# A change to a kernel

A Trainium2 kernel in raw Bass. Each change is traced through the code before it is run; then its result is given, and at the end why.

## The inputs

The reference program's inputs, by name, type and shape:

~~~text
x: float32 [100000, 32]
src: int32 [25000]
dst: int32 [25000]
edge_type_86: int32 [25000]
L1_gnn_theta: float32 [5]
L2_gnn_weight: float32 [16, 32, 32]
L2_gnn_w_comp: float32 [86, 16]
L2_gnn_self_loop_weight: float32 [32, 32]
L2_gnn_A1_w: float32 [32, 32]
L2_gnn_A1_b: float32 [32]
L2_gnn_A2_w: float32 [32, 32]
L2_gnn_A2_b: float32 [32]
L2_gnn_rel_emb: float32 [86, 32]
~~~

## The kernel

This version passes the check below. Parts that the changes do not touch are left out, as marked.

~~~python
import concourse.bass as bass
from concourse import mybir
from contextlib import ExitStack
N = 100000
E = 25000
D = 32
NREL, NBAS = 86, 16
L1_STEPS, L3_STEPS = 4, 10
ALPHA = 0.1
EPS = 1e-5
P = 128
EC = -(-E // P)
EW = EC * D
NCOL = -(-N // P)
NPAD = P * NCOL
PADNODE = NPAD - 1
FAR = 1.0e6
MAGIC = 12582912.0
PAYLOAD = D + 4 + 4 + 1
LAST_ROWS = E - (P - 1) * EC
DCH = 39
DCHUNKS = 20
DROWS = DCH * DCHUNKS
TAIL_P, TAIL_C = 32, 5
assert P * DROWS + TAIL_P * TAIL_C == N
UNROLL = 4
def build(nc, x, src, dst, etype, theta, w_basis, w_comp, w_self, a1t, a1b, a2t, a2b, rel, out):
    f32, f16, i32 = mybir.dt.float32, mybir.dt.float16, mybir.dt.int32
    ALU, ACT, AX = mybir.AluOpType, mybir.ActivationFunctionType, mybir.AxisListType
    V, S, T, G = nc.vector, nc.scalar, nc.tensor, nc.gpsimd
    rec_dram = nc.dram_tensor("node_records", (NPAD, 4), f32, kind="Internal").ap()
    pay_dram = nc.dram_tensor("payload_by_src", (P * EC, PAYLOAD), f32, kind="Internal").ap()
    u1_dram = nc.dram_tensor("l1_rows", (P * EC, D), f32, kind="Internal").ap()
    x2_dram = nc.dram_tensor("x2_rows", (P * EC, D), f32, kind="Internal").ap()
    h2_dram = nc.dram_tensor("h2_rows", (P * EC, D), f32, kind="Internal").ap()
    u3_dram = nc.dram_tensor("l3_rows", (P * EC, D), f32, kind="Internal").ap()
    ctx = ExitStack()
    with ctx:
        def sb(name, cols, dt=f32, parts=P):
            return ctx.enter_context(nc.sbuf_tensor(name, [parts, cols], dt))
        def sem(name):
            return ctx.enter_context(nc.semaphore(name))
        pay = sb("pay", EC * PAYLOAD)
        mf = sb("mf", 2 * EW + 4 * D)
        xd_t = sb("xd", EW)
        xs_t = sb("xs", EW)
        z_t = sb("z", EW)
        out_t = sb("outs", EW)
        def rows(ap):
            return ap.rearrange("p (c f) -> p c f", f=D)
        PAY = pay[:].rearrange("p (c w) -> p c w", w=PAYLOAD)
        M_f, F_f = mf[:, 0:EW], mf[:, EW:2 * EW]
        M, F = rows(M_f), rows(F_f)
        XY = mf[:].rearrange("p (c w) -> p c w", w=2 * D)
        XD, XS, Z, OUT = rows(xd_t[:]), rows(xs_t[:]), rows(z_t[:]), rows(out_t[:])
        U_f = pay[:, 0:EW]
        U = rows(U_f)
# ... lines 58 to 61 left out
        def col(n):
            return c[n][:, 0:EC]
        icols = {n: sb("i_" + n, EC, i32) for n in ["src", "dst", "et", "rank", "srcX", "dstX", "outD", "outS"]}
        icols["srcS"] = icols["src"]
        icols["l1"] = icols["rank"]
        icols["l3"] = icols["et"]
        iota_c = sb("iota_c", NCOL, f16)
        iota_p = sb("iota_p", P, f16)
        iota_r = sb("iota_r", NREL)
        ident = sb("ident", P)
        ident16 = sb("ident16", P, f16)
        upper = sb("upper", P)
        lower = sb("lower", P)
        wcarry = sb("wcarry", P)
# ... lines 76 to 78 left out
        RC = NBAS + 3 * D
# ... lines 80 to 82 left out
        small = sb("small", 4)
        last_row = sb("last_row", D)
        idle = sb("idle", 3)
# ... lines 86 to 88 left out
        ONEHOT_W = P + NCOL
        def onehot(b):
            o = b * ONEHOT_W
            return h16[:, o:o + P], h16[:, o + P:o + P + NCOL]
# ... lines 93 to 99 left out
        REC = rec_sb.rearrange("p (c w) -> p c w", w=4)
# ... lines 101 to 104 left out
        DW = DCH * D
# ... lines 106 to 108 left out
        dst1 = [mf[:, b * DCH:(b + 1) * DCH] for b in range(2)]
        dst2 = [mf[:, (2 + b) * DCH:(3 + b) * DCH] for b in range(2)]
        dst3 = [mf[:, (4 + b) * DCH:(5 + b) * DCH] for b in range(2)]
        oh = [pay[:, b * NREL:(b + 1) * NREL] for b in range(4)]
        o1 = 4 * NREL
        xyt = [pay[0:2 * D, o1 + b * P:o1 + (b + 1) * P] for b in range(4)]
        o2 = o1 + 4 * P
# ... lines 116 to 124 left out
        ps = [ctx.enter_context(nc.psum_tensor(f"ps{k}", [P, 1024], f32)) for k in range(4)]
        hist = [ps[0], ps[1]]
        R = ps[0]
        LK = [ps[1], ps[2]]
        KR = [LK[b][:, NCOL:NCOL + P] for b in range(2)]
        TP = [ps[3][:, 512 * b:512 * b + 64].bitcast(f16) for b in range(2)]
        MISC = ps[3][:, 768:768 + P]
        CAR = ps[3][:, 768 + P:768 + P + D]
# ... lines 133 to 136 left out
        SEMS = """padded edges_in weights_in pool_filled pool_consts dve_setup dve
# ... lines 138 to 142 left out
            keys_in keys_out carry_in carry_out carry1_in carry1_out carry3_in carry3_out
            u1_ready u1_stored m1_in l1_chain s2_ready s2_stored s_final
            h2src_in x2dst_in l2_oh l2_xin l2_xy l2_tr l2_tc l2_mm l2_cs l2_prod l2_done l2_scored gate_in gate_out
            turn1 turn3 u3_ready u3_stored m3_in l3_chain d_final outs_scattered outd_scattered""".split()
        s = {n: sem(n) for n in SEMS}
        block = ctx.enter_context(nc.Block())
        class Chain:
            def __init__(self, eng, sm, base=0, loop=None, per=0):
                self.eng, self.sm, self.n, self.base, self.loop, self.per = eng, sm, 0, base, loop, per
            def at(self, n):
                v = self.base + n
                return v if self.loop is None else self.loop * self.per + v
            def __call__(self, ins):
                self.n += 1
                ins.then_inc(self.sm, 1)
                self.eng.wait_ge(self.sm, self.at(self.n))
            def many(self, inss):
                for ins in inss:
                    self.n += 1
                    ins.then_inc(self.sm, 1)
                self.eng.wait_ge(self.sm, self.at(self.n))
        def bc(ap, n=D):
            return ap.unsqueeze(2).to_broadcast([ap.shape[0], ap.shape[1], n])
        def bf(ap, n=EC):
            return ap.unsqueeze(1).to_broadcast([ap.shape[0], n, ap.shape[1]])
        @block.sync
        def _(sp):
            for tile, arr in ((icols["src"], src), (icols["dst"], dst), (icols["et"], etype)):
                sp.wait_ge(s["padded"], 1)
                full = P - 16
                sp.dma_start(tile[0:full, :], arr[0:full * EC].rearrange("(p c) -> p c", c=EC)).then_inc(s["edges_in"], 16)
                sp.dma_start(tile[full:P - 1, :],
                             arr[full * EC:(P - 1) * EC].rearrange("(p c) -> p c", c=EC)).then_inc(s["edges_in"], 16)
                sp.dma_start(tile[P - 1:P, 0:LAST_ROWS],
                             arr[(P - 1) * EC:E].rearrange("(p c) -> p c", p=1)).then_inc(s["edges_in"], 16)
            sp.wait_ge(s["dve_setup"], 1)
            sp.dma_start(w_sb[:], w_basis.rearrange("i b o -> i (b o)")).then_inc(s["weights_in"], 16)
            sp.dma_start(rw_sb[:, 0:NBAS], w_comp).then_inc(s["weights_in"], 16)
            sp.dma_start(rw_sb[:, NBAS:NBAS + D], rel).then_inc(s["weights_in"], 16)
            sp.dma_start(rw_sb[:, NBAS + D:NBAS + 2 * D],
                         a1b.unsqueeze(0).to_broadcast([NREL, D])).then_inc(s["weights_in"], 16)
            sp.dma_start(b2_sb[:], a2b.unsqueeze(0).to_broadcast([NREL, D])).then_inc(s["weights_in"], 16)
            sp.dma_start(rxy_sb[0:D, NBAS + D:NBAS + 2 * D], a1t).then_inc(s["weights_in"], 16)
            sp.dma_start(rxy_sb[0:D, NBAS + 2 * D:RC], w_self).then_inc(s["weights_in"], 16)
            sp.dma_start(rxy_sb[D:2 * D, NBAS:NBAS + D], a2t).then_inc(s["weights_in"], 16)
            sp.dma_start(theta_sb[:], theta.unsqueeze(0).to_broadcast([P, L1_STEPS + 1])).then_inc(s["weights_in"], 16)
            sp.wait_ge(s["rec_ready"], 1)
            sp.dma_start(rec_dram.rearrange("(p c) w -> p (c w)", p=P), rec_sb).then_inc(s["rec_stored"], 16)
            sp.wait_ge(s["payload_out"], 16 * EC)
            sp.dma_start(pay[:], pay_dram.rearrange("(p c) w -> p (c w)", p=P)).then_inc(s["payload_in"], 16)
            with sp.Fori(0, L1_STEPS) as i:
                sp.wait_ge(s["u1_ready"], i + 1)
                sp.dma_start(u1_dram.rearrange("(p c) w -> p (c w)", p=P), U_f).then_inc(s["u1_stored"], 16)
            sp.wait_ge(s["s2_ready"], 1)
            sp.dma_start(x2_dram.rearrange("(p c) w -> p (c w)", p=P), xs_t[:]).then_inc(s["s2_stored"], 16)
            sp.dma_start(h2_dram.rearrange("(p c) w -> p (c w)", p=P), F_f).then_inc(s["s2_stored"], 16)
            with sp.Fori(0, L3_STEPS) as i:
                sp.wait_ge(s["u3_ready"], i + 1)
                sp.dma_start(u3_dram.rearrange("(p c) w -> p (c w)", p=P), U_f).then_inc(s["u3_stored"], 16)
        @block.gpsimd
        def _(pool):
            def gather(dest, table, idx, bound, sm):
                for k in range(EC):
                    G.indirect_dma_start(out=dest(k), out_offset=None, in_=table,
                                         in_offset=bass.IndirectOffsetOnAxis(ap=idx[:, k:k + 1], axis=0),
                                         bounds_check=bound, oob_is_err=False).then_inc(sm, 16)
            def scatter(table, source, idx, bound, sm):
                for k in range(EC):
                    G.indirect_dma_start(out=table, out_offset=bass.IndirectOffsetOnAxis(ap=idx[:, k:k + 1], axis=0),
                                         in_=source(k), in_offset=None,
                                         bounds_check=bound, oob_is_err=False).then_inc(sm, 16)
            for k in ("src", "dst"):
                G.memset(icols[k][:], PADNODE)
            G.memset(icols["et"][:], 0).then_inc(s["padded"], 1)
            G.iota(iota_c[:], [[1, NCOL]], base=0, channel_multiplier=0, allow_small_or_imprecise_dtypes=True)
            G.iota(iota_p[:], [[1, P]], base=0, channel_multiplier=0, allow_small_or_imprecise_dtypes=True)
            G.iota(iota_r[:], [[1, NREL]], base=0, channel_multiplier=0, allow_small_or_imprecise_dtypes=True)
            G.iota(col("linear"), [[1, EC]], base=0, channel_multiplier=EC, allow_small_or_imprecise_dtypes=True)
            G.memset(ident[:], 0.0)
            G.memset(upper[:], 1.0)
            G.memset(idle[:], 0.0).then_inc(s["turn1"], 1)
            G.memset(ident16[:], 0.0).then_inc(s["turn3"], 1)
            G.memset(lower[:], 1.0).then_inc(s["pool_filled"], 1)
            pool.wait_ge(s["pool_filled"], 1)
            for t in (ident, ident16):
                G.affine_select(out=t[:], in_=t[:], compare_op=ALU.not_equal, fill=1.0, base=0,
# ... lines 229 to 245 left out
            with pool.Fori(0, L1_STEPS) as i:
                pool.wait_ge(s["u1_stored"], 16 * i + 16)
                pool.wait_ge(s["turn1"], i + 1)
                G.tensor_tensor(idle[:, 0:1], idle[:, 1:2], idle[:, 1:2], ALU.add).then_inc(s["turn1"], 1)
                gather(lambda k: M[:, k, :], u1_dram, icols["l1"], P * EC - 1, s["m1_in"])
            pool.wait_ge(s["s2_stored"], 32)
            gather(lambda k: XD[:, k, :], x2_dram, icols["dstX"], P * EC - 1, s["x2dst_in"])
            pool.wait_ge(s["s_final"], 1)
            gather(lambda k: XY[:, k, 0:D], h2_dram, icols["srcX"], P * EC - 1, s["h2src_in"])
            pool.wait_ge(s["dense_out"], 16 * (DCHUNKS + 1))
            scatter(out, lambda k: OUT[:, k, :], icols["outS"], N - 1, s["outs_scattered"])
            with pool.Fori(0, L3_STEPS) as i:
                pool.wait_ge(s["u3_stored"], 16 * i + 16)
                pool.wait_ge(s["turn3"], i + 1)
                G.tensor_tensor(idle[:, 2:3], idle[:, 1:2], idle[:, 1:2], ALU.add).then_inc(s["turn3"], 1)
                gather(lambda k: M[:, k, :], u3_dram, icols["l3"], P * EC - 1, s["m3_in"])
            pool.wait_ge(s["d_final"], 1)
            scatter(out, lambda k: XD[:, k, :], icols["outD"], N - 1, s["outd_scattered"])
            pool.wait_ge(s["outs_scattered"], 16 * EC)
            pool.wait_ge(s["outd_scattered"], 16 * EC)
        @block.vector
        def _(dve):
            link = Chain(dve, s["dve"])
            def tt(o, a, b, op):
                return V.tensor_tensor(o, a, b, op)
            def ts(o, a, s1, s2, op0, op1=None):
                return V.tensor_scalar(o, a, s1, s2, op0, op1) if op1 is not None else V.tensor_scalar(o, a, s1, None, op0)
            roots = [0]
            def root(o, a):
                roots[0] += 1
                V.tensor_copy(col("sq_in"), a).then_inc(s["root_in"], 1)
                dve.wait_ge(s["root_out"], roots[0])
                link(V.reciprocal(o, col("sq_out")))
            def layernorm(xin, hout, tmp, chain=link):
                chain(V.tensor_reduce(col("st1"), xin, AX.X, ALU.add))
                chain(ts(col("st1"), col("st1"), 1.0 / D, None, ALU.mult))
                chain(tt(tmp, xin, bc(col("st1")), ALU.subtract))
                chain(tt(hout, tmp, tmp, ALU.mult))
                chain(V.tensor_reduce(col("st2"), hout, AX.X, ALU.add))
                chain(ts(col("st2"), col("st2"), 1.0 / D, EPS, ALU.mult, ALU.add))
                root(col("st1"), col("st2"))
                chain(V.scalar_tensor_tensor(out=hout, in0=tmp, scalar=0.0, in1=bc(col("st1")), op0=ALU.max, op1=ALU.mult))
            link(V.memset(xd_t[:], 0.0))
            link(V.memset(xs_t[:], 0.0))
            link(V.memset(z16, 0.0))
# ... lines 291 to 332 left out
            def build_tile(t, b, freed):
                dve.wait_ge(s["tile_free"], freed)
                op_, oc_ = onehot(b)
                V.tensor_scalar(op_, iota_p[:], c["kp0"][:, bass.ds(t, 1)], None, ALU.is_equal)
                V.tensor_copy(key_col[:, b:b + 1], c["kn"][:, bass.ds(t, 1)])
                V.tensor_scalar(oc_, iota_c[:], c["kc0"][:, bass.ds(t, 1)], None, ALU.is_equal).then_inc(s["tile_built"], 1)
# ... lines 339 to 367 left out
            link(V.tensor_copy(icols["l3"][:], PAY[:, :, D + 2]))
            link(V.tensor_copy(icols["dstX"][:], PAY[:, :, D + 4]))
            link(tt(col("tmp"), PAY[:, :, D + 6], col("linear"), ALU.not_equal))
            link(V.tensor_copy(col("score"), icols["dst"][:]))
            link(V.scalar_tensor_tensor(out=icols["outD"][:], in0=col("tmp"), scalar=FAR, in1=col("score"), op0=ALU.mult, op1=ALU.add))
            link(V.tensor_copy(col("dcnt"), PAY[:, :, D + 7]))
            V.memset(small[:, 3:4], 0.0).then_inc(s["payload_ready"], 1)
            link(tt(XD, XD, OUT, ALU.add))
            dve.wait_ge(s["weights_in"], 16 * 9)
            link(V.tensor_reduce(theta_sum[:], theta_sb[:], AX.X, ALU.add))
# ... lines 378 to 380 left out
            def dense_pair(slots, pn, cn, chain, number):
                nb = len(slots)
                w = cn * D
                X = [dx[sl][0:pn, 0:w] for sl in slots]
# ... lines 385 to 414 left out
            PER = 2 * 2 * (3 * 5 + 2 + 2)
# ... lines 416 to 423 left out
            SRC, SEND_S, CNT_S, CNT_D = PAY[:, :, PAYLOAD - 1], PAY[:, :, D], PAY[:, :, D + 1], PAY[:, :, D + 3]
# ... lines 425 to 432 left out
            link(V.tensor_copy(col("scalef"), CNT_S))
            root(col("dis"), col("scalef"))
            seg = [0]
            def segments():
                seg[0] += 1
                kn = col("kn")
                link(V.memset(c["cont"][:], 0.0))
                link(tt(c["cont"][:, 1:EC], kn[:, 1:EC], kn[:, 0:EC - 1], ALU.is_equal))
                link(ts(col("head"), kn, kn[:, 0:1], None, ALU.is_equal))
                V.tensor_copy(small[:, 0:1], kn[:, 0:1]).then_inc(s["keys_in"], 1)
                dve.wait_ge(s["keys_out"], seg[0])
                link(V.scalar_tensor_tensor(out=wcarry[:], in0=MISC, scalar=kn[:, EC - 1:EC], in1=upper[:],
                                            op0=ALU.is_equal, op1=ALU.mult))
            def segment_sums(chain, m, ins, outs, number, tmp):
                chain.many([V.tensor_tensor_scan(Z[:, :, f], col("cont"), m[:, :, f], 0.0, ALU.mult, ALU.add)
                            for f in range(D)])
                V.tensor_copy(last_row[:], Z[:, EC - 1, :]).then_inc(ins, 1)
                dve.wait_ge(outs, number)
                chain(tt(tmp, bf(CAR), bc(col("head")), ALU.mult))
                chain(tt(Z, Z, tmp, ALU.add))
            segments()
            dve.wait_ge(s["dense_out"], 16 * (DCHUNKS + 1))
            segment_sums(link, PAY[:, :, 0:D], s["carry_in"], s["carry_out"], 1, OUT)
            dve.wait_ge(s["xsrc_in"], 16 * EC)
# ... lines 457 to 478 left out
            layernorm(XS, F, Z)
            V.tensor_copy(small[:, 2:3], small[:, 3:4]).then_inc(s["s2_ready"], 1)
            V.scalar_tensor_tensor(out=OUT, in0=F, scalar=ALPHA, in1=XS, op0=ALU.mult, op1=ALU.add).then_inc(s["s_final"], 1)
            link(V.tensor_copy(col("kn"), icols["dst"][:]))
            segments()
            root(col("dis"), col("dcnt"))
            dve.wait_ge(s["x2dst_in"], 16 * EC)
            dve.wait_ge(s["h2src_in"], 16 * EC)
            dve.wait_ge(s["s2_stored"], 32)
            layernorm(XD, XY[:, 0:EC, D:2 * D], Z)
            def build_types(t, b):
                V.tensor_scalar(oh[b], iota_r[:], c["et"][:, bass.ds(t, 1)], None, ALU.is_equal).then_inc(s["l2_oh"], 1)
            CUR = XS
            V.memset(small[:, 2:3], 0.0).then_inc(s["l2_xin"], 1)
            V.memset(sums[:, 7:8], 0.0).then_inc(s["l2_prod"], 1)
            build_types(0, 0)
# ... lines 495 to 513 left out
            dve.wait_ge(s["l2_done"], EC)
            ts(col("score"), col("score"), float(D) ** -0.5, 0.0, ALU.mult, ALU.max).then_inc(s["gate_in"], 1)
            dve.wait_ge(s["gate_out"], 1)
            link(tt(M, Z, bc(col("sq_out")), ALU.mult))
            segment_sums(link, M, s["carry_in"], s["carry_out"], 2, F)
            dve.wait_ge(s["l2_cs"], EC)
            link(tt(Z, Z, CUR, ALU.add))
            link(V.scalar_tensor_tensor(out=XD, in0=Z, scalar=0.0, in1=XD, op0=ALU.max, op1=ALU.add))
            layernorm(XD, F, Z)
            link(tt(U, F, bc(col("dis")), ALU.mult))
            link(V.memset(M_f, 0.0))
            V.tensor_copy(small[:, 2:3], small[:, 3:4]).then_inc(s["u3_ready"], 1)
            link(ts(col("scalef"), col("dis"), 1.0 - ALPHA, None, ALU.mult))
            link(ts(F, F, ALPHA, None, ALU.mult))
            PER3 = D + 2 + 3
            with dve.Fori(0, L3_STEPS) as i:
                ch = Chain(dve, s["l3_chain"], 0, i, PER3)
                dve.wait_ge(s["m3_in"], 16 * EC * i + 16 * EC)
                segment_sums(ch, M, s["carry3_in"], s["carry3_out"], i + 1, U)
                ch(tt(Z, Z, bc(col("scalef")), ALU.mult))
                ch(tt(Z, Z, F, ALU.add))
                ch(tt(U, Z, bc(col("dis")), ALU.mult))
                V.tensor_copy(small[:, 2:3], small[:, 3:4]).then_inc(s["u3_ready"], 1)
                assert ch.n == PER3
            tt(XD, XD, Z, ALU.add).then_inc(s["d_final"], 1)
        @block.scalar
        def _(act):
            roots = [0]
            def root(n):
                for _ in range(n):
                    roots[0] += 1
                    act.wait_ge(s["root_in"], roots[0])
                    S.activation(col("sq_out"), col("sq_in"), ACT.Sqrt).then_inc(s["root_out"], 1)
            with act.Fori(0, EC // 4) as i:
                for b in range(4):
# ... lines 549 to 601 left out
            def turned(t, b):
                act.wait_ge(s["l2_tr"], t + 1)
                S.copy(xyt[b], XYTp[b % 2])
                S.copy(oht[b], OTp[b % 2]).then_inc(s["l2_tc"], 1)
            turned(0, 0)
            with act.Fori(0, EC // 4) as i:
                for b in range(4):
                    t = 4 * i + b
                    S.copy(xyc[(b + 2) % 4].unsqueeze(1), XY[:, bass.ds(t + 2, 1), :]).then_inc(s["l2_xy"], 1)
                    turned(t + 1, (b + 1) % 4)
                    act.wait_ge(s["l2_mm"], t + 1)
                    S.copy(XS[:, bass.ds(t, 1), :], PSm[b % 2][:, RC - D:RC].unsqueeze(1))
                    S.copy(cs[b][:, 0:RC - D], PSm[b % 2][:, 0:RC - D]).then_inc(s["l2_cs"], 1)
            act.wait_ge(s["gate_in"], 1)
            S.activation(col("sq_out"), col("score"), ACT.Tanh).then_inc(s["gate_out"], 1)
            root(1)
        @block.tensor
        def _(pe):
            H0 = 512
            halves = ((0, H0), (H0, NCOL))
            def zeros(start, k):
                for a, b in halves:
                    ins = T.matmul(hist[k][:, a:b], z16[:, 0:P], z16[:, 0:b - a], start=start, stop=not start)
                return ins
# ... lines 626 to 646 left out
            def turn(t, b):
                pe.wait_ge(s["tile_built"], t + 1)
                T.transpose(TP[b % 2], onehot(b)[0], ident16[:]).then_inc(s["tile_turned"], 1)
# ... lines 650 to 664 left out
            def first_keys(k):
                pe.wait_ge(s["keys_in"], k)
                T.matmul(MISC, small[:, 0:1].to_broadcast([P, P]), ident[:], start=True, stop=True).then_inc(s["keys_out"], 1)
            def carry(ins, outs, number):
                pe.wait_ge(ins, number)
                T.matmul(CAR, wcarry[:], last_row[:], start=True, stop=True).then_inc(outs, 1)
            first_keys(1)
            carry(s["carry_in"], s["carry_out"], 1)
            with pe.Fori(0, L1_STEPS) as i:
                carry(s["carry1_in"], s["carry1_out"], i + 1)
            first_keys(2)
            pe.wait_ge(s["h2src_in"], 16 * EC)
            def l2_turn(t, b):
                pe.wait_ge(s["l2_oh"], t + 1)
                pe.wait_ge(s["l2_xy"], t + 1)
                T.transpose(OTp[b % 2], oh[b], ident[:])
                T.transpose(XYTp[b % 2], xyc[b], ident[:]).then_inc(s["l2_tr"], 1)
            l2_turn(0, 0)
            with pe.Fori(0, EC // 4) as i:
                for b in range(4):
                    t = 4 * i + b
                    l2_turn(t + 1, (b + 1) % 4)
                    pe.wait_ge(s["l2_tc"], t + 1)
                    pe.wait_ge(s["l2_prod"], t)
                    T.matmul(PWm[b % 2], xyt[b][0:D, :], w_sb[:], start=True, stop=True)
                    T.matmul(PSm[b % 2], oht[b], rw_sb[:], start=True, stop=False)
                    T.matmul(PSm[b % 2], xyt[b], rxy_sb[:], start=False, stop=True).then_inc(s["l2_mm"], 1)
            carry(s["carry_in"], s["carry_out"], 2)
            with pe.Fori(0, L3_STEPS) as i:
                carry(s["carry3_in"], s["carry3_out"], i + 1)
def kernel(x, src, dst, edge_type_86, L1_gnn_theta, L2_gnn_weight, L2_gnn_w_comp, L2_gnn_self_loop_weight,
           L2_gnn_A1_w, L2_gnn_A1_b, L2_gnn_A2_w, L2_gnn_A2_b, L2_gnn_rel_emb):
    import numpy as np
    import concourse.bacc as bacc
    from concourse.bass_utils import run_bass_kernel_spmd
    nc = bacc.Bacc("TRN2", target_bir_lowering=False, num_devices=1)
    given = {
        "x": x, "src": src, "dst": dst, "etype": edge_type_86, "theta": L1_gnn_theta,
        "w_basis": np.transpose(np.asarray(L2_gnn_weight), (1, 0, 2)), "w_comp": L2_gnn_w_comp,
        "w_self": L2_gnn_self_loop_weight, "a1t": np.transpose(np.asarray(L2_gnn_A1_w)), "a1b": L2_gnn_A1_b,
        "a2t": np.transpose(np.asarray(L2_gnn_A2_w)), "a2b": L2_gnn_A2_b, "rel": L2_gnn_rel_emb,
    }
    arrays, args = {}, {}
    for name, a in given.items():
        a = np.ascontiguousarray(a)
        arrays["in_" + name] = a
        args[name] = nc.dram_tensor("in_" + name, a.shape, mybir.dt.from_np(a.dtype), kind="ExternalInput").ap()
    args["out"] = nc.dram_tensor("out_0", (N, D), mybir.dt.float32, kind="ExternalOutput").ap()
    build(nc, **args)
    r = run_bass_kernel_spmd(nc, [arrays], core_ids=[0])
    return r.results[0]["out_0"]
~~~

## The check

Each version is built for the chip and then run in the instruction-level simulator with its race detector on. The run must end, and the outputs must be finite and agree with the reference within bounds. A version can fail by a data race, a semaphore race, a deadlock, NaN or inf, wrong values, a read of memory that it has not written, or a refusal by the build. The simulator fills memory that was never written with NaN and refuses most reads of bytes that still belong to an earlier tile.

## Change 1, to the kernel above

~~~diff
--- before.py
+++ after.py
@@ -17,6 +17,10 @@
 FAR = 1.0e6
 MAGIC = 12582912.0
 PAYLOAD = D + 4 + 4 + 1
+W = 64
+GW = 60
+SPLIT = 32768.0
+OWNW = D + 2
 LAST_ROWS = E - (P - 1) * EC
 DCH = 39
 DCHUNKS = 20
@@ -33,7 +37,10 @@
     u1_dram = nc.dram_tensor("l1_rows", (P * EC, D), f32, kind="Internal").ap()
     x2_dram = nc.dram_tensor("x2_rows", (P * EC, D), f32, kind="Internal").ap()
     h2_dram = nc.dram_tensor("h2_rows", (P * EC, D), f32, kind="Internal").ap()
-    u3_dram = nc.dram_tensor("l3_rows", (P * EC, D), f32, kind="Internal").ap()
+    u0_dram = nc.dram_tensor("l3_first_rows", (P * EC, D), f32, kind="Internal").ap()
+    own_dram = nc.dram_tensor("l3_own_rows", (P * EC, OWNW), f32, kind="Internal").ap()
+    map_dram = nc.dram_tensor("l3_slots", (P * EC, 1), f32, kind="Internal").ap()
+    u3_dram = nc.dram_tensor("l3_rows", (P * EC + P * W, D), f32, kind="Internal").ap()
     ctx = ExitStack()
     with ctx:
         def sb(name, cols, dt=f32, parts=P):
@@ -65,7 +72,17 @@
         icols["srcS"] = icols["src"]
         icols["l1"] = icols["rank"]
         icols["l3"] = icols["et"]
+        c["own"] = c["kp0"]
+        c["dst_out"] = c["scalef"]
         iota_c = sb("iota_c", NCOL, f16)
+        lists = iota_c[:].bitcast(f32)
+        listi = iota_c[:].bitcast(i32)
+        extra = sb("extra", 2 * W)
+        pf0, pf1, owni, homei = (listi[:, k * W:(k + 1) * W] for k in range(4))
+        contc, headc = lists[:, 4 * W:5 * W], lists[:, 5 * W:6 * W]
+        disc, ac, ahc = (c["kc0"][:, k * W:(k + 1) * W] for k in range(3))
+        slotf, nohome = extra[:, 0:W], extra[:, W:2 * W]
+        fits = sb("fits", 1, i32, 1)
         iota_p = sb("iota_p", P, f16)
         iota_r = sb("iota_r", NREL)
         ident = sb("ident", P)
@@ -109,6 +126,17 @@
         dst1 = [mf[:, b * DCH:(b + 1) * DCH] for b in range(2)]
         dst2 = [mf[:, (2 + b) * DCH:(3 + b) * DCH] for b in range(2)]
         dst3 = [mf[:, (4 + b) * DCH:(5 + b) * DCH] for b in range(2)]
+        CW = W * D
+        wc = lower
+        Mc_f, Uc_f = mf[:, 0:CW], mf[:, CW:2 * CW]
+        Mc, Uc, Bc = (rows(mf[:, k * CW:(k + 1) * CW]) for k in range(3))
+        ownc_f = xs_t[:, 0:W * OWNW]
+        OWNC = ownc_f.rearrange("p (q w) -> p q w", w=OWNW)
+        Fc = rows(pay[:, 0:CW])
+        Zc, Tc, Oc = (rows(z_t[:, k * CW:(k + 1) * CW]) for k in range(3))
+        ownt_f = pay[:, 0:EC * OWNW]
+        OWNT = ownt_f.rearrange("p (c w) -> p c w", w=OWNW)
+        wt = pay[:, EC * OWNW:EC * OWNW + P]
         oh = [pay[:, b * NREL:(b + 1) * NREL] for b in range(4)]
         o1 = 4 * NREL
         xyt = [pay[0:2 * D, o1 + b * P:o1 + (b + 1) * P] for b in range(4)]
@@ -143,6 +171,9 @@
             keys_in keys_out carry_in carry_out carry1_in carry1_out carry3_in carry3_out
             u1_ready u1_stored m1_in l1_chain s2_ready s2_stored s_final
             h2src_in x2dst_in l2_oh l2_xin l2_xy l2_tr l2_tc l2_mm l2_cs l2_prod l2_done l2_scored gate_in gate_out
+            list_in list_out fits_set map_stored list_ready
+            own_ready own_stored own_in u0_stored uc_ready uc_stored mc_in lc_chain lc_carry_in lc_carry_out
+            map_out slots_in slots_ready first_zero dfull_ready dfull_out dc_ready dc_out rootc_in rootc_out rootf_in rootf_out
             turn1 turn3 u3_ready u3_stored m3_in l3_chain d_final outs_scattered outd_scattered""".split()
         s = {n: sem(n) for n in SEMS}
         block = ctx.enter_context(nc.Block())
@@ -186,6 +217,8 @@
             sp.dma_start(rxy_sb[0:D, NBAS + 2 * D:RC], w_self).then_inc(s["weights_in"], 16)
             sp.dma_start(rxy_sb[D:2 * D, NBAS:NBAS + D], a2t).then_inc(s["weights_in"], 16)
             sp.dma_start(theta_sb[:], theta.unsqueeze(0).to_broadcast([P, L1_STEPS + 1])).then_inc(s["weights_in"], 16)
+            sp.wait_ge(s["pool_consts"], 1)
+            sp.dma_start(map_dram.rearrange("(p c) w -> p (c w)", p=P), col("linear")).then_inc(s["map_stored"], 16)
             sp.wait_ge(s["rec_ready"], 1)
             sp.dma_start(rec_dram.rearrange("(p c) w -> p (c w)", p=P), rec_sb).then_inc(s["rec_stored"], 16)
             sp.wait_ge(s["payload_out"], 16 * EC)
@@ -196,18 +229,32 @@
             sp.wait_ge(s["s2_ready"], 1)
             sp.dma_start(x2_dram.rearrange("(p c) w -> p (c w)", p=P), xs_t[:]).then_inc(s["s2_stored"], 16)
             sp.dma_start(h2_dram.rearrange("(p c) w -> p (c w)", p=P), F_f).then_inc(s["s2_stored"], 16)
-            with sp.Fori(0, L3_STEPS) as i:
-                sp.wait_ge(s["u3_ready"], i + 1)
-                sp.dma_start(u3_dram.rearrange("(p c) w -> p (c w)", p=P), U_f).then_inc(s["u3_stored"], 16)
+            sp.wait_ge(s["fits_set"], 1)
+            longest = sp.value_load(fits[0:1, 0:1], min_val=0, max_val=EC)
+            with sp.If(longest <= GW):
+                sp.wait_ge(s["own_ready"], 1)
+                sp.dma_start(own_dram.rearrange("(p c) w -> p (c w)", p=P), ownt_f).then_inc(s["own_stored"], 16)
+                sp.wait_ge(s["uc_ready"], 1)
+                sp.dma_start(u0_dram.rearrange("(p c) w -> p (c w)", p=P), z_t[:]).then_inc(s["u0_stored"], 16)
+                sp.wait_ge(s["uc_ready"], 2)
+                sp.dma_start(u3_dram[0:P * EC].rearrange("(p c) w -> p (c w)", p=P), F_f).then_inc(s["uc_stored"], 16)
+                with sp.Fori(0, L3_STEPS - 1) as i:
+                    sp.wait_ge(s["uc_ready"], i + 3)
+                    sp.dma_start(u3_dram[P * EC:P * EC + P * W].rearrange("(p c) w -> p (c w)", p=P),
+                                 Uc_f).then_inc(s["uc_stored"], 16)
+            with sp.Else():
+                with sp.Fori(0, L3_STEPS) as i:
+                    sp.wait_ge(s["u3_ready"], i + 1)
+                    sp.dma_start(u3_dram[0:P * EC].rearrange("(p c) w -> p (c w)", p=P), U_f).then_inc(s["u3_stored"], 16)
         @block.gpsimd
         def _(pool):
-            def gather(dest, table, idx, bound, sm):
-                for k in range(EC):
+            def gather(dest, table, idx, bound, sm, n=EC):
+                for k in range(n):
                     G.indirect_dma_start(out=dest(k), out_offset=None, in_=table,
                                          in_offset=bass.IndirectOffsetOnAxis(ap=idx[:, k:k + 1], axis=0),
                                          bounds_check=bound, oob_is_err=False).then_inc(sm, 16)
-            def scatter(table, source, idx, bound, sm):
-                for k in range(EC):
+            def scatter(table, source, idx, bound, sm, n=EC, first=0):
+                for k in range(first, first + n):
                     G.indirect_dma_start(out=table, out_offset=bass.IndirectOffsetOnAxis(ap=idx[:, k:k + 1], axis=0),
                                          in_=source(k), in_offset=None,
                                          bounds_check=bound, oob_is_err=False).then_inc(sm, 16)
@@ -216,6 +263,7 @@
             G.memset(icols["et"][:], 0).then_inc(s["padded"], 1)
             G.iota(iota_c[:], [[1, NCOL]], base=0, channel_multiplier=0, allow_small_or_imprecise_dtypes=True)
             G.iota(iota_p[:], [[1, P]], base=0, channel_multiplier=0, allow_small_or_imprecise_dtypes=True)
+            G.iota(slotf, [[1, W]], base=P * EC, channel_multiplier=W, allow_small_or_imprecise_dtypes=True)
             G.iota(iota_r[:], [[1, NREL]], base=0, channel_multiplier=0, allow_small_or_imprecise_dtypes=True)
             G.iota(col("linear"), [[1, EC]], base=0, channel_multiplier=EC, allow_small_or_imprecise_dtypes=True)
             G.memset(ident[:], 0.0)
@@ -254,15 +302,43 @@
             gather(lambda k: XY[:, k, 0:D], h2_dram, icols["srcX"], P * EC - 1, s["h2src_in"])
             pool.wait_ge(s["dense_out"], 16 * (DCHUNKS + 1))
             scatter(out, lambda k: OUT[:, k, :], icols["outS"], N - 1, s["outs_scattered"])
-            with pool.Fori(0, L3_STEPS) as i:
-                pool.wait_ge(s["u3_stored"], 16 * i + 16)
-                pool.wait_ge(s["turn3"], i + 1)
-                G.tensor_tensor(idle[:, 2:3], idle[:, 1:2], idle[:, 1:2], ALU.add).then_inc(s["turn3"], 1)
-                gather(lambda k: M[:, k, :], u3_dram, icols["l3"], P * EC - 1, s["m3_in"])
-            pool.wait_ge(s["d_final"], 1)
-            scatter(out, lambda k: XD[:, k, :], icols["outD"], N - 1, s["outd_scattered"])
+            pool.wait_ge(s["list_ready"], 1)
+            longest = pool.value_load(fits[0:1, 0:1], min_val=0, max_val=EC)
+            with pool.If(longest <= GW):
+                pool.wait_ge(s["map_stored"], 16)
+                scatter(map_dram, lambda k: slotf[:, k:k + 1], homei, P * EC - 1, s["map_out"], GW)
+                pool.wait_ge(s["map_out"], 16 * GW)
+                gather(lambda k: ac[:, k:k + 1], map_dram, pf0, P * EC - 1, s["slots_in"], GW)
+                pool.wait_ge(s["u0_stored"], 16)
+                pool.wait_ge(s["first_zero"], 1)
+                gather(lambda k: Mc[:, k, :], u0_dram, pf0, P * EC - 1, s["mc_in"], GW)
+                pool.wait_ge(s["own_stored"], 16)
+                gather(lambda k: OWNC[:, k, :], own_dram, owni, P * EC - 1, s["own_in"], GW)
+                pool.wait_ge(s["dfull_ready"], 1)
+                pool.wait_ge(s["slots_ready"], 1)
+                fill = -(-EC // (L3_STEPS - 1))
+                done = 0
+                for k in range(1, L3_STEPS):
+                    n = min(fill, EC - done)
+                    scatter(out, lambda q: XD[:, q, :], icols["outD"], N - 1, s["dfull_out"], n, done)
+                    done += n
+                    pool.wait_ge(s["uc_stored"], 16 * (k + 1))
+                    gather(lambda q: Mc[:, q, :], u3_dram, pf1, P * EC + P * W - 1, s["mc_in"], GW)
+                assert done == EC
+                pool.wait_ge(s["dc_ready"], 1)
+                scatter(out, lambda k: Oc[:, k, :], homei, N - 1, s["dc_out"], GW)
+                pool.wait_ge(s["dfull_out"], 16 * EC)
+                pool.wait_ge(s["dc_out"], 16 * GW)
+            with pool.Else():
+                with pool.Fori(0, L3_STEPS) as i:
+                    pool.wait_ge(s["u3_stored"], 16 * i + 16)
+                    pool.wait_ge(s["turn3"], i + 1)
+                    G.tensor_tensor(idle[:, 2:3], idle[:, 1:2], idle[:, 1:2], ALU.add).then_inc(s["turn3"], 1)
+                    gather(lambda k: M[:, k, :], u3_dram, icols["l3"], P * EC - 1, s["m3_in"])
+                pool.wait_ge(s["d_final"], 1)
+                scatter(out, lambda k: XD[:, k, :], icols["outD"], N - 1, s["outd_scattered"])
+                pool.wait_ge(s["outd_scattered"], 16 * EC)
             pool.wait_ge(s["outs_scattered"], 16 * EC)
-            pool.wait_ge(s["outd_scattered"], 16 * EC)
         @block.vector
         def _(dve):
             link = Chain(dve, s["dve"])
@@ -270,21 +346,27 @@
                 return V.tensor_tensor(o, a, b, op)
             def ts(o, a, s1, s2, op0, op1=None):
                 return V.tensor_scalar(o, a, s1, s2, op0, op1) if op1 is not None else V.tensor_scalar(o, a, s1, None, op0)
-            roots = [0]
+            def roots(sin, sout):
+                count = [0]
+                def root(chain, o, a, w=EC):
+                    count[0] += 1
+                    V.tensor_copy(c["sq_in"][:, 0:w], a).then_inc(s[sin], 1)
+                    dve.wait_ge(s[sout], count[0])
+                    chain(V.reciprocal(o, c["sq_out"][:, 0:w]))
+                return root
+            root_main = roots("root_in", "root_out")
+            def layernorm(xin, hout, tmp, chain=link, root=root_main, w=EC):
+                m, v = c["st1"][:, 0:w], c["st2"][:, 0:w]
+                chain(V.tensor_reduce(m, xin, AX.X, ALU.add))
+                chain(ts(m, m, 1.0 / D, None, ALU.mult))
+                chain(tt(tmp, xin, bc(m), ALU.subtract))
+                chain(tt(hout, tmp, tmp, ALU.mult))
+                chain(V.tensor_reduce(v, hout, AX.X, ALU.add))
+                chain(ts(v, v, 1.0 / D, EPS, ALU.mult, ALU.add))
+                root(chain, m, v, w)
+                chain(V.scalar_tensor_tensor(out=hout, in0=tmp, scalar=0.0, in1=bc(m), op0=ALU.max, op1=ALU.mult))
             def root(o, a):
-                roots[0] += 1
-                V.tensor_copy(col("sq_in"), a).then_inc(s["root_in"], 1)
-                dve.wait_ge(s["root_out"], roots[0])
-                link(V.reciprocal(o, col("sq_out")))
-            def layernorm(xin, hout, tmp, chain=link):
-                chain(V.tensor_reduce(col("st1"), xin, AX.X, ALU.add))
-                chain(ts(col("st1"), col("st1"), 1.0 / D, None, ALU.mult))
-                chain(tt(tmp, xin, bc(col("st1")), ALU.subtract))
-                chain(tt(hout, tmp, tmp, ALU.mult))
-                chain(V.tensor_reduce(col("st2"), hout, AX.X, ALU.add))
-                chain(ts(col("st2"), col("st2"), 1.0 / D, EPS, ALU.mult, ALU.add))
-                root(col("st1"), col("st2"))
-                chain(V.scalar_tensor_tensor(out=hout, in0=tmp, scalar=0.0, in1=bc(col("st1")), op0=ALU.max, op1=ALU.mult))
+                root_main(link, o, a)
             link(V.memset(xd_t[:], 0.0))
             link(V.memset(xs_t[:], 0.0))
             link(V.memset(z16, 0.0))
@@ -371,6 +453,7 @@
             link(V.tensor_copy(col("score"), icols["dst"][:]))
             link(V.scalar_tensor_tensor(out=icols["outD"][:], in0=col("tmp"), scalar=FAR, in1=col("score"), op0=ALU.mult, op1=ALU.add))
             link(V.tensor_copy(col("dcnt"), PAY[:, :, D + 7]))
+            link(V.tensor_copy(col("own"), PAY[:, :, D + 6]))
             V.memset(small[:, 3:4], 0.0).then_inc(s["payload_ready"], 1)
             link(tt(XD, XD, OUT, ALU.add))
             dve.wait_ge(s["weights_in"], 16 * 9)
@@ -450,6 +533,79 @@
                 dve.wait_ge(outs, number)
                 chain(tt(tmp, bf(CAR), bc(col("head")), ALU.mult))
                 chain(tt(Z, Z, tmp, ALU.add))
+            listed = [0]
+            def ask(column):
+                listed[0] += 1
+                V.tensor_copy(small[:, 3:4], column).then_inc(s["list_in"], 1)
+                dve.wait_ge(s["list_out"], listed[0])
+            def compact(ptr, own, outi):
+                last8 = slice(EC, EC + 4)
+                rev, act, code, vals = c["tmp"], c["tmp2"], c["st1"], c["st2"][:, 0:W]
+                valid, ownf, aux, keep = (c["sq_out"][:, 0:W], c["sq_out"][:, W:2 * W], c["sq_out"][:, 2 * W:3 * W],
+                                          c["st2"][:, W:2 * W])
+                lin = col("linear")
+                link(ts(rev[:, 0:EC], lin, lin[:, 0:1], -1.0, ALU.subtract, ALU.mult))
+                link(ts(rev[:, 0:EC], rev[:, 0:EC], float(EC), SPLIT, ALU.add, ALU.mult))
+                link(ts(act[:, 0:EC], ptr, FAR / 2, None, ALU.is_lt))
+                link(V.scalar_tensor_tensor(out=act[:, 0:EC], in0=lin, scalar=E - 0.5, in1=act[:, 0:EC],
+                                            op0=ALU.is_lt, op1=ALU.mult))
+                link(V.tensor_reduce(small[:, 0:1], act[:, 0:EC], AX.X, ALU.add))
+                ask(small[:, 0:1])
+                link(V.tensor_reduce(small[:, 1:2], MISC, AX.X, ALU.max))
+                link(ts(small[:, 0:1], small[:, 1:2], GW + 0.5, FAR, ALU.is_lt, ALU.mult))
+                link(V.tensor_copy(fits[0:1, 0:1], small[0:1, 1:2]))
+                link(V.tensor_tensor_scan(code[:, 0:EC], col("cont"), act[:, 0:EC], 0.0, ALU.mult, ALU.add))
+                ask(code[:, EC - 1:EC])
+                link(V.tensor_copy(small[:, 1:2], MISC[:, 0:1]))
+                link(V.scalar_tensor_tensor(out=code[:, 0:EC], in0=col("head"), scalar=small[:, 1:2], in1=code[:, 0:EC],
+                                            op0=ALU.mult, op1=ALU.add))
+                link(ts(code[:, 0:EC], code[:, 0:EC], 0.0, small[:, 0:1], ALU.is_gt, ALU.mult))
+                link(V.tensor_copy(col("sq_in"), outi))
+                link(tt(col("sq_in"), col("sq_in"), code[:, 0:EC], ALU.add))
+                link(V.tensor_copy(outi, col("sq_in")))
+                def extract(value, idx):
+                    link(V.memset(code[:, last8], 0.0))
+                    link(tt(code[:, 0:EC], rev[:, 0:EC], value, ALU.add))
+                    link(tt(code[:, 0:EC], code[:, 0:EC], act[:, 0:EC], ALU.mult))
+                    for r in range(W // 8):
+                        link(V.max(out=vals[:, 8 * r:8 * r + 8], in_=code[:]))
+                        link(V.match_replace(out=code[:], in_to_replace=vals[:, 8 * r:8 * r + 8], in_values=code[:],
+                                             imm_value=0.0))
+                    link(ts(aux, vals, 1.0 / SPLIT, -0.4, ALU.mult, ALU.add))
+                    link(ts(aux, aux, MAGIC, None, ALU.add))
+                    link(ts(aux, aux, MAGIC, None, ALU.subtract))
+                    link(V.scalar_tensor_tensor(out=ownf, in0=aux, scalar=-SPLIT, in1=vals, op0=ALU.mult, op1=ALU.add))
+                    link(ts(valid, vals, 0.0, None, ALU.is_gt))
+                    link(ts(aux, vals, 0.0, FAR, ALU.is_le, ALU.mult))
+                    link(tt(idx, ownf, aux, ALU.add))
+                extract(ptr, pf0)
+                extract(own, owni)
+                link(V.scalar_tensor_tensor(out=keep, in0=valid, scalar=-1.0, in1=ownf, op0=ALU.add, op1=ALU.add))
+                link(V.memset(contc, 0.0))
+                link(tt(contc[:, 1:W], keep[:, 1:W], keep[:, 0:W - 1], ALU.is_equal))
+                link(ts(headc, keep, own[:, 0:1], None, ALU.is_equal))
+                link(V.tensor_reduce(small[:, 0:1], keep, AX.X, ALU.max))
+                link(tt(small[:, 0:1], small[:, 0:1], own[:, EC - 1:EC], ALU.is_equal))
+                link(V.tensor_reduce(small[:, 1:2], headc, AX.X, ALU.max))
+                ask(small[:, 1:2])
+                link(V.tensor_copy(wt, MISC))
+                ask(small[:, 1:2])
+                link(ts(small[:, 2:3], MISC[:, 0:1], 0.0, None, ALU.is_gt))
+                link(ts(wc[:], wcarry[:], small[:, 0:1], None, ALU.mult))
+                link(V.tensor_copy(small[:, 1:2], own[:, EC - 1:EC]))
+                link(ts(aux, keep, small[:, 1:2], small[:, 2:3], ALU.is_equal, ALU.mult))
+                link(tt(aux[:, 0:W - 1], aux[:, 0:W - 1], contc[:, 1:W], ALU.max))
+                link(tt(aux, valid, aux, ALU.is_gt))
+                link(ts(nohome, aux, -FAR, FAR, ALU.mult, ALU.add))
+                link(tt(homei, ownf, nohome, ALU.add))
+                link(ts(aux, valid, -1.0, 1.0, ALU.mult, ALU.add))
+                link(tt(contc[:, 1:W], contc[:, 1:W], aux[:, 1:W], ALU.max))
+                link(V.memset(ac, 2 * FAR))
+            def compact_sums(chain, number):
+                chain.many([V.tensor_tensor_scan(Zc[:, :, f], contc, Mc[:, :, f], 0.0, ALU.mult, ALU.add)
+                            for f in range(D)])
+                V.tensor_copy(last_row[:], Zc[:, W - 1, :]).then_inc(s["lc_carry_in"], 1)
+                dve.wait_ge(s["lc_carry_in"], number)
             segments()
             dve.wait_ge(s["dense_out"], 16 * (DCHUNKS + 1))
             segment_sums(link, PAY[:, :, 0:D], s["carry_in"], s["carry_out"], 1, OUT)
@@ -482,6 +638,11 @@
             link(V.tensor_copy(col("kn"), icols["dst"][:]))
             segments()
             root(col("dis"), col("dcnt"))
+            link(V.tensor_copy(col("dst_out"), icols["outD"][:]))
+            link(V.tensor_copy(col("nsrc"), icols["l3"][:]))
+            compact(col("nsrc"), col("own"), icols["outD"][:])
+            V.tensor_copy(small[:, 3:4], small[:, 1:2]).then_inc(s["fits_set"], 1)
+            V.tensor_copy(small[:, 2:3], small[:, 1:2]).then_inc(s["list_ready"], 1)
             dve.wait_ge(s["x2dst_in"], 16 * EC)
             dve.wait_ge(s["h2src_in"], 16 * EC)
             dve.wait_ge(s["s2_stored"], 32)
@@ -519,23 +680,82 @@
             dve.wait_ge(s["l2_cs"], EC)
             link(tt(Z, Z, CUR, ALU.add))
             link(V.scalar_tensor_tensor(out=XD, in0=Z, scalar=0.0, in1=XD, op0=ALU.max, op1=ALU.add))
-            layernorm(XD, F, Z)
-            link(tt(U, F, bc(col("dis")), ALU.mult))
-            link(V.memset(M_f, 0.0))
-            V.tensor_copy(small[:, 2:3], small[:, 3:4]).then_inc(s["u3_ready"], 1)
-            link(ts(col("scalef"), col("dis"), 1.0 - ALPHA, None, ALU.mult))
-            link(ts(F, F, ALPHA, None, ALU.mult))
-            PER3 = D + 2 + 3
-            with dve.Fori(0, L3_STEPS) as i:
-                ch = Chain(dve, s["l3_chain"], 0, i, PER3)
-                dve.wait_ge(s["m3_in"], 16 * EC * i + 16 * EC)
-                segment_sums(ch, M, s["carry3_in"], s["carry3_out"], i + 1, U)
-                ch(tt(Z, Z, bc(col("scalef")), ALU.mult))
-                ch(tt(Z, Z, F, ALU.add))
-                ch(tt(U, Z, bc(col("dis")), ALU.mult))
+            longest = dve.value_load(fits[0:1, 0:1], min_val=0, max_val=EC)
+            with dve.If(longest <= GW):
+                ch = Chain(dve, s["lc_chain"])
+                rootc = roots("rootc_in", "rootc_out")
+                ch(V.tensor_copy(OWNT[:, :, 0:D], XD))
+                ch(V.tensor_copy(OWNT[:, :, D], col("dcnt")))
+                ch(V.memset(ownc_f, 0.0))
+                V.tensor_copy(OWNT[:, :, D + 1], col("dst_out")).then_inc(s["own_ready"], 1)
+                layernorm(XD, F, Z, ch, rootc)
+                ch(V.memset(Mc_f, 0.0))
+                V.tensor_copy(small[:, 2:3], small[:, 3:4]).then_inc(s["first_zero"], 1)
+                tt(Z, F, bc(col("dis")), ALU.mult).then_inc(s["uc_ready"], 1)
+                V.scalar_tensor_tensor(out=XD, in0=F, scalar=ALPHA, in1=XD, op0=ALU.mult, op1=ALU.add).then_inc(s["dfull_ready"], 1)
+                dve.wait_ge(s["uc_ready"], 1)
+                dve.wait_ge(s["dfull_ready"], 1)
+                ts(F, Z, ALPHA, None, ALU.mult).then_inc(s["uc_ready"], 1)
+                dve.wait_ge(s["slots_in"], 16 * GW)
+                V.tensor_copy(pf1, ac).then_inc(s["slots_ready"], 1)
+                dve.wait_ge(s["slots_ready"], 1)
+                dve.wait_ge(s["own_in"], 16 * GW)
+                dve.wait_ge(s["own_stored"], 16)
+                dve.wait_ge(s["u0_stored"], 16)
+                dve.wait_ge(s["uc_stored"], 16)
+                x3c = OWNC[:, :, 0:D]
+                ch(ts(disc, OWNC[:, :, D], 1.0, None, ALU.max))
+                rootc(ch, disc, disc, W)
+                layernorm(x3c, Bc, Tc, ch, rootc, W)
+                ch(V.scalar_tensor_tensor(out=x3c, in0=Bc, scalar=ALPHA, in1=x3c, op0=ALU.mult, op1=ALU.add))
+                ch(V.scalar_tensor_tensor(out=Bc, in0=Bc, scalar=ALPHA, in1=bc(disc), op0=ALU.mult, op1=ALU.mult))
+                ch(V.scalar_tensor_tensor(out=ac, in0=disc, scalar=1.0 - ALPHA, in1=disc, op0=ALU.mult, op1=ALU.mult))
+                ch(tt(ahc, ac, headc, ALU.mult))
+                base = ch.n
+                PERC = D + 4
+                with dve.Fori(0, L3_STEPS - 1) as i:
+                    chl = Chain(dve, s["lc_chain"], base, i, PERC)
+                    dve.wait_ge(s["mc_in"], 16 * GW * i + 16 * GW)
+                    compact_sums(chl, i + 1)
+                    chl(tt(Zc, Zc, bc(ac), ALU.mult))
+                    chl(tt(Zc, Zc, Bc, ALU.add))
+                    dve.wait_ge(s["lc_carry_out"], i + 1)
+                    chl(tt(Tc, bf(CAR, W), bc(ahc), ALU.mult))
+                    chl(tt(Uc, Zc, Tc, ALU.add))
+                    V.tensor_copy(small[:, 2:3], small[:, 3:4]).then_inc(s["uc_ready"], 1)
+                    assert chl.n == PERC
+                ch = Chain(dve, s["lc_chain"], base + (L3_STEPS - 1) * PERC)
+                ch(ts(disc, disc, 1.0 - ALPHA, None, ALU.mult))
+                ch(tt(ahc, disc, headc, ALU.mult))
+                ch(tt(nohome, nohome, OWNC[:, :, D + 1], ALU.add))
+                ch(V.tensor_copy(homei, nohome))
+                dve.wait_ge(s["mc_in"], 16 * GW * L3_STEPS)
+                compact_sums(ch, L3_STEPS)
+                ch(tt(Zc, Zc, bc(disc), ALU.mult))
+                ch(tt(Zc, Zc, x3c, ALU.add))
+                dve.wait_ge(s["lc_carry_out"], L3_STEPS)
+                ch(tt(Tc, bf(CAR, W), bc(ahc), ALU.mult))
+                tt(Oc, Zc, Tc, ALU.add).then_inc(s["dc_ready"], 1)
+            with dve.Else():
+                ch = Chain(dve, s["l3_chain"])
+                layernorm(XD, F, Z, ch, roots("rootf_in", "rootf_out"))
+                ch(tt(U, F, bc(col("dis")), ALU.mult))
+                ch(V.memset(M_f, 0.0))
                 V.tensor_copy(small[:, 2:3], small[:, 3:4]).then_inc(s["u3_ready"], 1)
-                assert ch.n == PER3
-            tt(XD, XD, Z, ALU.add).then_inc(s["d_final"], 1)
+                ch(ts(col("scalef"), col("dis"), 1.0 - ALPHA, None, ALU.mult))
+                ch(ts(F, F, ALPHA, None, ALU.mult))
+                base = ch.n
+                PER3 = D + 2 + 3
+                with dve.Fori(0, L3_STEPS) as i:
+                    ch = Chain(dve, s["l3_chain"], base, i, PER3)
+                    dve.wait_ge(s["m3_in"], 16 * EC * i + 16 * EC)
+                    segment_sums(ch, M, s["carry3_in"], s["carry3_out"], i + 1, U)
+                    ch(tt(Z, Z, bc(col("scalef")), ALU.mult))
+                    ch(tt(Z, Z, F, ALU.add))
+                    ch(tt(U, Z, bc(col("dis")), ALU.mult))
+                    V.tensor_copy(small[:, 2:3], small[:, 3:4]).then_inc(s["u3_ready"], 1)
+                    assert ch.n == PER3
+                tt(XD, XD, Z, ALU.add).then_inc(s["d_final"], 1)
         @block.scalar
         def _(act):
             roots = [0]
@@ -614,7 +834,15 @@
                     S.copy(cs[b][:, 0:RC - D], PSm[b % 2][:, 0:RC - D]).then_inc(s["l2_cs"], 1)
             act.wait_ge(s["gate_in"], 1)
             S.activation(col("sq_out"), col("score"), ACT.Tanh).then_inc(s["gate_out"], 1)
-            root(1)
+            longest = act.value_load(fits[0:1, 0:1], min_val=0, max_val=EC)
+            def branch_roots(sin, sout, widths):
+                for k, w in enumerate(widths):
+                    act.wait_ge(s[sin], k + 1)
+                    S.activation(c["sq_out"][:, 0:w], c["sq_in"][:, 0:w], ACT.Sqrt).then_inc(s[sout], 1)
+            with act.If(longest <= GW):
+                branch_roots("rootc_in", "rootc_out", [EC, W, W])
+            with act.Else():
+                branch_roots("rootf_in", "rootf_out", [EC])
         @block.tensor
         def _(pe):
             H0 = 512
@@ -673,6 +901,14 @@
             with pe.Fori(0, L1_STEPS) as i:
                 carry(s["carry1_in"], s["carry1_out"], i + 1)
             first_keys(2)
+            pe.wait_ge(s["list_in"], 1)
+            T.matmul(MISC, small[:, 3:4].to_broadcast([P, P]), ident[:], start=True, stop=True).then_inc(s["list_out"], 1)
+            pe.wait_ge(s["list_in"], 2)
+            T.matmul(MISC[:, 0:1], wcarry[:], small[:, 3:4], start=True, stop=True).then_inc(s["list_out"], 1)
+            pe.wait_ge(s["list_in"], 3)
+            T.transpose(MISC, wcarry[:], ident[:]).then_inc(s["list_out"], 1)
+            pe.wait_ge(s["list_in"], 4)
+            T.matmul(MISC[:, 0:1], wt, small[:, 3:4], start=True, stop=True).then_inc(s["list_out"], 1)
             pe.wait_ge(s["h2src_in"], 16 * EC)
             def l2_turn(t, b):
                 pe.wait_ge(s["l2_oh"], t + 1)
@@ -690,8 +926,14 @@
                     T.matmul(PSm[b % 2], oht[b], rw_sb[:], start=True, stop=False)
                     T.matmul(PSm[b % 2], xyt[b], rxy_sb[:], start=False, stop=True).then_inc(s["l2_mm"], 1)
             carry(s["carry_in"], s["carry_out"], 2)
-            with pe.Fori(0, L3_STEPS) as i:
-                carry(s["carry3_in"], s["carry3_out"], i + 1)
+            longest = pe.value_load(fits[0:1, 0:1], min_val=0, max_val=EC)
+            with pe.If(longest <= GW):
+                with pe.Fori(0, L3_STEPS) as i:
+                    pe.wait_ge(s["lc_carry_in"], i + 1)
+                    T.matmul(CAR, wc[:], last_row[:], start=True, stop=True).then_inc(s["lc_carry_out"], 1)
+            with pe.Else():
+                with pe.Fori(0, L3_STEPS) as i:
+                    carry(s["carry3_in"], s["carry3_out"], i + 1)
 def kernel(x, src, dst, edge_type_86, L1_gnn_theta, L2_gnn_weight, L2_gnn_w_comp, L2_gnn_self_loop_weight,
            L2_gnn_A1_w, L2_gnn_A1_b, L2_gnn_A2_w, L2_gnn_A2_b, L2_gnn_rel_emb):
     import numpy as np
~~~

### Trace

1. Hunks in order.
   - Constants W=64, GW=60, OWNW=34. DRAM u0, own and map are added; u3 grows to 25088+8192 rows.
   - Views: `own` over kp0, `dst_out` over scalef, lists over iota_c, disc/ac/ahc over kc0. `extra` and `fits` are new.
   - Views over mf, xs, z and pay; wc over lower, wt in pay. New semaphores.
   - SP: map store, then If/Else with u0, own and u3 stores. Pool: slotf iota, then two branches.
   - DVE: root factories, own copy, `compact`, `compact_sums`, two branches. ACT: branch roots. PE: four list matmuls and a branch carry loop.

2. Do the overlays fit? EC=196 and NCOL=782. iota_c holds 782 f16 = 391 words; the lists need 6·64=384. Bc ends at 6144, inside M's 6272, so it does not touch F_f. OWNC takes 64·34=2176 of 6272 in xs. wt is pay 6664:6792 of 8036. The widths of the `c` tiles are left out; `code[:, last8]` needs 200 columns and the kc0 and sq_out views need 192. `extra` adds 512 bytes. The space total cannot be formed.

3. Are overlaid bytes still live? iota_c, kp0 and kc0 serve `build_tile`, long before. `own` is filled by `link(V.tensor_copy(col("own"), PAY[:, :, D + 6]))` before U overwrites pay. `outD` is saved to dst_out before `compact` changes it. Other uses of nsrc, tmp2 and lower are in left-out lines. wt lies beyond U_f, and PE reads it before `list_out` 4; L2's pay buffers start after that.

4. Does the ask exchange order MISC? Ask 1: DVE writes small[:,3:4], list_in becomes 1, PE writes MISC, list_out becomes 1, and a linked reduction reads MISC. Asks 2, 3 and 4 repeat this, and each MISC read is linked before the next list_in. There are four asks and four PE waits. DVE, the only printed other reader of that bank here, is waiting while PE writes. Each matmul has `start=True, stop=True`, so the clearing of bits that the Trainium skill's PSUM page describes breaks no open sum. Closed.

5. Are the values right in `extract`? The code is (196−j)·32768+value, at most about 6.45 million, below 2^24 and exact. Inactive FAR pointers are multiplied by act=0. Decoding subtracts 0.4; a fraction up to 25087/32768=0.766 becomes 0.366 and rounds down, and 0 becomes −0.4 and rounds up to the same integer. Eight rounds of eight list 64 rows in row order. Empty slots give ownf=0, valid=0, keep=−1, index FAR: out of bounds, so skipped by the gather.

6. Do carries survive compaction? contc is set to 1 on empty slots, so `last_row` at slot 63 holds the last valid run. wc keeps a partition's row only if max keep equals its last key. headc marks slots with the partition's first key. Ask 4 with wt = wcarryᵀ gives row m the count of later partitions that continue m's last key with an active slot, so a home goes only to the last active slot of a node. Fully inactive partitions contribute zero; wcarry links partitions directly. The sums match.

7. Is the arithmetic the same? Nodes without active inputs keep U=α·h·dis, which is `ts(F, Z, ALPHA...)`, and output x+α·h, which is the dfull line. Compact nodes use ac=(1−α)dis², Bc=α·h·dis, and a final disc=(1−α)dis plus x3c. The 10 steps are gather 1 from u0 and gathers 2 to 10 from u3. outD gets FAR on compact nodes, homei FAR on the rest, so their output rows are disjoint.

8. Semaphore counts. uc_ready: 1 (Z), 2 (F), then 3..11 in nine trips. SP waits 1, 2, then i+3 = 3..11. uc_stored: 16, then to 160; pool waits 16(k+1) = 32..160. mc_in: 960 per gather; trip 0 waits 960, trip 4 waits 4800, trip 8 waits 8640, the tail waits 9600. PERC=D+4=36: 32 scans plus Zc·ac, +Bc, Tc, Uc. lc_carry reaches 10 on both sides. The dfull chunks are ceil(196/9)=22, eight of 22 and one of 20, total 196. rootc widths EC, W, W match a full layernorm, disc, and a compact layernorm; the Else branch uses one root. All agree.

9. Can a gather overwrite Mc while scans read it? Gather k waits for uc_stored, which follows the Uc store, which follows `uc_ready` after the chained scans. Uc is rewritten in trip i+1 only after mc_in, issued after the Uc store had landed. CAR: trip i's Tc read is chained before the next lc_carry_in, and PE waits for that. last_row is rewritten after lc_carry_out. Closed.

10. Can z, F or OWNC be overwritten under a DMA? `dve.wait_ge(s["own_stored"], 16)`, `u0_stored` and `uc_stored` precede Tc, Zc and Bc writes. The OWNC memset is chained before own_ready, which gates the gather. XD is not written after dfull_ready. pf1 is copied from ac after slots_in, ac is rewritten after slots_ready, and pool waits for slots_ready before using pf1. homei is changed after the loop; its map scatter finished at map_out, before slots_in.

11. Is unwritten memory read? Every u3 row below 25088 is written by the F store and every slot row by Uc_f, all 64 columns; Mc is zeroed and columns 60 to 63 stay zero. OWNC's tail is zero and `max` 1 keeps disc finite. ac starts at 2·FAR, so empty slots stay out of bounds. map_dram is fully stored before the scatter. SP waits for pool_consts, whose increment is left out, but Pool does not depend on this store.

12. Is OWNT (pay to 6664) still in use by L2? DVE waited `l2_cs` EC. ACT's last `turned(EC)`, and with it PE's last turn, precede that increment in their queues. Closed by the l2_cs wait.

13. Do branches see fits? It is written by a linked copy. SP follows fits_set, pool list_ready, ACT gate_in, PE carry_in 2: all later DVE increments. No later write to it exists, so all engines take the same branch. Whether the builder accepts `sp.Else()` cannot be told from the printed lines.

14. Weighing: no fault follows from the printed lines. The riskiest new access is the gather into Mc under the scans, closed by `pool.wait_ge(s["uc_stored"], 16 * (k + 1))`. What remains is widths and liveness of hidden tiles and space. A pass is the likelier result.

Verdict before the run: it passes the check (chance of passing: 77 in 100).

### Result

The version passed the check.

## Why change 1 passed

A near version failed with a semaphore race:

~~~text
SemaphoreRace: Pool (I-5853) waits for semaphore $180 uc_stored >= 16, which can be met by SP (I-109) (incremented it to 16) and also by SP (I-111) (incremented it to 32): on hardware the wait may pass after either.
~~~

From that version to this one (the hunks that bear on the fault; one other is left out):

~~~diff
--- before.py
+++ after.py
@@ -173,5 +173,5 @@
             h2src_in x2dst_in l2_oh l2_xin l2_xy l2_tr l2_tc l2_mm l2_cs l2_prod l2_done l2_scored gate_in gate_out
             list_in list_out fits_set map_stored list_ready
-            own_ready own_stored own_in uc_ready uc_stored mc_in lc_chain lc_carry_in lc_carry_out
+            own_ready own_stored own_in u0_stored uc_ready uc_stored mc_in lc_chain lc_carry_in lc_carry_out
             map_out slots_in slots_ready first_zero dfull_ready dfull_out dc_ready dc_out rootc_in rootc_out rootf_in rootf_out
             turn1 turn3 u3_ready u3_stored m3_in l3_chain d_final outs_scattered outd_scattered""".split()
@@ -236,5 +236,5 @@
                 sp.dma_start(own_dram.rearrange("(p c) w -> p (c w)", p=P), ownt_f).then_inc(s["own_stored"], 16)
                 sp.wait_ge(s["uc_ready"], 1)
-                sp.dma_start(u0_dram.rearrange("(p c) w -> p (c w)", p=P), z_t[:]).then_inc(s["uc_stored"], 16)
+                sp.dma_start(u0_dram.rearrange("(p c) w -> p (c w)", p=P), z_t[:]).then_inc(s["u0_stored"], 16)
                 sp.wait_ge(s["uc_ready"], 2)
                 sp.dma_start(u3_dram[0:P * EC].rearrange("(p c) w -> p (c w)", p=P), F_f).then_inc(s["uc_stored"], 16)
@@ -310,5 +310,5 @@
                 pool.wait_ge(s["map_out"], 16 * GW)
                 gather(lambda k: ac[:, k:k + 1], map_dram, pf0, P * EC - 1, s["slots_in"], GW)
-                pool.wait_ge(s["uc_stored"], 16)
+                pool.wait_ge(s["u0_stored"], 16)
                 pool.wait_ge(s["first_zero"], 1)
                 gather(lambda k: Mc[:, k, :], u0_dram, pf0, P * EC - 1, s["mc_in"], GW)
@@ -323,5 +323,5 @@
                     scatter(out, lambda q: XD[:, q, :], icols["outD"], N - 1, s["dfull_out"], n, done)
                     done += n
-                    pool.wait_ge(s["uc_stored"], 16 * (k + 2))
+                    pool.wait_ge(s["uc_stored"], 16 * (k + 1))
                     gather(lambda q: Mc[:, q, :], u3_dram, pf1, P * EC + P * W - 1, s["mc_in"], GW)
                 assert done == EC
@@ -701,5 +702,6 @@
                 dve.wait_ge(s["own_in"], 16 * GW)
                 dve.wait_ge(s["own_stored"], 16)
-                dve.wait_ge(s["uc_stored"], 32)
+                dve.wait_ge(s["u0_stored"], 16)
+                dve.wait_ge(s["uc_stored"], 16)
                 x3c = OWNC[:, :, 0:D]
                 ch(ts(disc, OWNC[:, :, D], 1.0, None, ALU.max))
~~~

The place most likely to break is the completion count of SP's stores. In the near version the `u0_dram` store and the F store to `u3_dram` both incremented `uc_stored`. SP issued the second after `uc_ready` 2, which DVE raises without waiting for the first store to land, so both could be in flight. Pool's `pool.wait_ge(s["uc_stored"], 16)` could then pass on either. The message says so: met by SP (I-109), to 16, and by SP (I-111), to 32.

The Trainium skill's DMA page gives the rule: a DMA's 16 is the sum of separate engine completions, so two DMAs in flight on one semaphore can fill the count before the first has landed. The gather could then read `u0_dram` too early.

Here the first store increments `u0_stored`, and Pool waits for that. `uc_stored` keeps ten stores, never two in flight. The F store is waited for by `dve.wait_ge(s["uc_stored"], 16)` before DVE raises `uc_ready` 3. Each Uc store after the first needs `uc_ready` from a trip that waited for a gather, which Pool issued after `pool.wait_ge(s["uc_stored"], 16 * (k + 1))`, 32 to 144; the wait for 160 follows the last store.

On a chip. No chip run of this version is shown, and a pass in the simulator leaves that open.

The trace in hindsight. The forecast was right. Steps 8 to 10 carried it: the counts recompute (ten `uc_stored` increments of 16, 160; `mc_in` 9600; 8·22+20=196), and the gather waits hold. They never asked whether two stores on one semaphore can be in flight, which is what the near version failed on.

Step 11 is false in "Pool does not depend on this store": Pool runs `pool.wait_ge(s["map_stored"], 16)` in the compact branch. Step 4's "Each matmul has `start=True, stop=True`" holds for three of the four list instructions; the one for ask 3 is `T.transpose(MISC, wcarry[:], ident[:])`, printed without those flags.

Steps 2, 3 and 11 rested partly on left-out lines. The pass settles the space doubt of step 2 and the `sp.Else()` doubt of step 13 for the build.

To carry over. When stores are added to a DMA stream, check for each wait below the final count that no DMA beyond those it counts can be issued on the same semaphore before the counted ones have landed; otherwise order that DMA after the wait or after the counted ones have landed, or give the counted ones their own semaphore.
